# Startup staging order of Wq, Wk, context and Wv loads, and reordering of the FFN chunk pipeline on the scalar, vector and tensor engines

A Trainium2 kernel in raw Bass, reviewed for correctness before it was run.

## The reference

~~~python
import numpy as np
import jax
import jax.numpy as jnp
def _softmax(x, axis=-1):
    return jax.nn.softmax(x, axis=axis)
def _gelu(x):
    return jax.nn.gelu(x, approximate=True)
def _silu(x):
    return jax.nn.silu(x)
def _sigmoid(x):
    return jax.nn.sigmoid(x)
def _layernorm(x, axis=-1, eps=1e-05):
    m = jnp.mean(x, axis=axis, keepdims=True)
    v = jnp.var(x, axis=axis, keepdims=True)
    return (x - m) / jnp.sqrt(v + eps)
def _scatter_add(tgt, idx, src, axis=0):
    return tgt.at[idx].add(src)
def _segment_sum(src, seg, n):
    return jax.ops.segment_sum(src, seg, n)
kernel_name = 'mk_flamingo_gated_d1_seqx_r8_93fcab'
def setup_inputs(seed: int=0):
    np.random.seed(seed)
    _w = jnp.asarray
    def _rec_inputs():
        import jax
        import jax.numpy as jnp
        _rk = jax.random.key(seed)
        x = -0.0003929 + 0.9999 * jax.random.normal(jax.random.fold_in(_rk, 1), (8, 56, 512), jnp.float32)
        _lenS = 56 - jax.random.randint(jax.random.fold_in(_rk, 7), (8,), 0, max(1, 56 // 4) + 1, jnp.int32)
        _lenS2 = 1500 - jax.random.randint(jax.random.fold_in(_rk, 8), (8,), 0, max(1, 1500 // 4) + 1, jnp.int32)
        _ctx_4096P = jax.random.normal(jax.random.fold_in(_rk, 11), (8, 16, 512), jnp.float32)
        _ctx_4096c = jax.random.dirichlet(jax.random.fold_in(_rk, 511), 0.3 * jnp.ones((16,), jnp.float32), (8, 1500))
        _ctx_4096t = jnp.einsum('bsk,bkd->bsd', _ctx_4096c, _ctx_4096P)
        _ctx_4096t = _ctx_4096t * jax.lax.rsqrt(jnp.mean(jnp.square(_ctx_4096t)) + 1e-12) * 0.953939
        ctx_4096 = 2.81802e-05 + 1.00001 * (_ctx_4096t + 0.3 * jax.random.normal(jax.random.fold_in(_rk, 611), (8, 1500, 512), jnp.float32))
        _g = jax.random.normal(jax.random.fold_in(_rk, 9001), (2, 1), jnp.float32)
        _g = jnp.sign(_g) * jnp.maximum(jnp.abs(_g), 1.0) + (_g == 0) * 1.0
        g_xattn = _g[0]
        g_ffn = _g[1]
        return (x, ctx_4096, g_xattn, g_ffn)
    x, ctx_4096, g_xattn, g_ffn = _rec_inputs()
    def _L0_xattn_setup():
        import jax, jax.numpy as jnp
        import numpy as np
        B, S, F = (2, 256, 512)
        HQ, HKV, D = (32, 8, 128)
        REP = HQ // HKV
        key = jax.random.key(seed)
        ks = jax.random.split(key, 6)
        scale = 0.02
        return {'query': jax.random.normal(ks[0], (B, S, F), jnp.float32), 'value': jax.random.normal(ks[1], (B, S, F), jnp.float32), 'wq': jax.random.normal(ks[2], (F, HQ * D), jnp.float32) * scale, 'wk': jax.random.normal(ks[3], (F, HKV * D), jnp.float32) * scale, 'wv': jax.random.normal(ks[4], (F, HKV * D), jnp.float32) * scale, 'wo': jax.random.normal(ks[5], (HQ * D, F), jnp.float32) * scale}
    _L0_xattn_all = _L0_xattn_setup()
    _L0_xattn_in = {k: v for k, v in _L0_xattn_all.items() if k in ('wq', 'wk', 'wv', 'wo')}
    del _L0_xattn_all
    def _L0_ffn_setup():
        import jax, jax.numpy as jnp
        import numpy as np
        LORA_SCALING = 1.0 / 2.0
        def _qlora_linear(x, wq, A, B):
            w = jnp.tile(wq, (1, 4))
            base = x @ w.T
            lora = x @ A.T @ B.T
            return base + lora * LORA_SCALING
        key = jax.random.key(seed)
        ks = jax.random.split(key, 10)
        d, h, r = (512, 1376, 2)
        return {'x': jax.random.normal(ks[0], (16, 1, d), dtype=jnp.float32), 'w1q': jax.random.normal(ks[1], (h, d // 4), dtype=jnp.float32) * 0.02, 'a1': jax.random.normal(ks[2], (r, d), dtype=jnp.float32) * 0.02, 'b1': jax.random.normal(ks[3], (h, r), dtype=jnp.float32) * 0.02, 'w3q': jax.random.normal(ks[4], (h, d // 4), dtype=jnp.float32) * 0.02, 'a3': jax.random.normal(ks[5], (r, d), dtype=jnp.float32) * 0.02, 'b3': jax.random.normal(ks[6], (h, r), dtype=jnp.float32) * 0.02, 'w2q': jax.random.normal(ks[7], (d, h // 4), dtype=jnp.float32) * 0.02, 'a2': jax.random.normal(ks[8], (r, h), dtype=jnp.float32) * 0.02, 'b2': jax.random.normal(ks[9], (d, r), dtype=jnp.float32) * 0.02}
    _L0_ffn_all = _L0_ffn_setup()
    _L0_ffn_in = {k: v for k, v in _L0_ffn_all.items() if k in ('w1q', 'a1', 'b1', 'w3q', 'a3', 'b3', 'w2q', 'a2', 'b2')}
    del _L0_ffn_all
    return {'x': x, 'ctx_4096': ctx_4096, 'g_xattn': g_xattn, 'g_ffn': g_ffn, 'L0_xattn_wq': _L0_xattn_in['wq'], 'L0_xattn_wk': _L0_xattn_in['wk'], 'L0_xattn_wv': _L0_xattn_in['wv'], 'L0_xattn_wo': _L0_xattn_in['wo'], 'L0_ffn_w1q': _L0_ffn_in['w1q'], 'L0_ffn_a1': _L0_ffn_in['a1'], 'L0_ffn_b1': _L0_ffn_in['b1'], 'L0_ffn_w3q': _L0_ffn_in['w3q'], 'L0_ffn_a3': _L0_ffn_in['a3'], 'L0_ffn_b3': _L0_ffn_in['b3'], 'L0_ffn_w2q': _L0_ffn_in['w2q'], 'L0_ffn_a2': _L0_ffn_in['a2'], 'L0_ffn_b2': _L0_ffn_in['b2']}
def reference(x, ctx_4096, g_xattn, g_ffn, L0_xattn_wq, L0_xattn_wk, L0_xattn_wv, L0_xattn_wo, L0_ffn_w1q, L0_ffn_a1, L0_ffn_b1, L0_ffn_w3q, L0_ffn_a3, L0_ffn_b3, L0_ffn_w2q, L0_ffn_a2, L0_ffn_b2):
    import jax
    import jax.numpy as jnp
    def _L0_xattn_ref(query, value, wq, wk, wv, wo):
        import jax, jax.numpy as jnp
        import numpy as np
        B, S, F = (2, 256, 512)
        HQ, HKV, D = (32, 8, 128)
        REP = HQ // HKV
        key = value
        b, tq, _ = query.shape
        tk = key.shape[1]
        q = (query @ wq).reshape(b, tq, HQ, D)
        k = (key @ wk).reshape(b, tk, HKV, D)
        v = (value @ wv).reshape(b, tk, HKV, D)
        k = jnp.repeat(k, REP, axis=2)
        v = jnp.repeat(v, REP, axis=2)
        q = q * (1.0 / jnp.sqrt(jnp.asarray(D, q.dtype)))
        scores = jnp.einsum('bqhd,bkhd->bhqk', q, k)
        probs = jax.nn.softmax(scores, axis=-1)
        out = jnp.einsum('bhqk,bkhd->bqhd', probs, v).reshape(b, tq, HQ * D)
        return out @ wo
    def _L0_ffn_ref(x, w1q, a1, b1, w3q, a3, b3, w2q, a2, b2):
        import jax, jax.numpy as jnp
        import numpy as np
        LORA_SCALING = 1.0 / 2.0
        def _qlora_linear(x, wq, A, B):
            w = jnp.tile(wq, (1, 4))
            base = x @ w.T
            lora = x @ A.T @ B.T
            return base + lora * LORA_SCALING
        gate = jax.nn.silu(_qlora_linear(x, w1q, a1, b1))
        up = _qlora_linear(x, w3q, a3, b3)
        return _qlora_linear(gate * up, w2q, a2, b2)
    x = x + jnp.tanh(g_xattn[0]) * _L0_xattn_ref(_layernorm(x, axis=-1), ctx_4096, L0_xattn_wq, L0_xattn_wk, L0_xattn_wv, L0_xattn_wo)
    x = x + jnp.tanh(g_ffn[0]) * _L0_ffn_ref(_layernorm(x, axis=-1), L0_ffn_w1q, L0_ffn_a1, L0_ffn_b1, L0_ffn_w3q, L0_ffn_a3, L0_ffn_b3, L0_ffn_w2q, L0_ffn_a2, L0_ffn_b2)
    return x
_drawn_inputs = setup_inputs
def setup_inputs(seed=0):
    import zlib
    import numpy as np
    out = dict(_drawn_inputs(seed))
    spreads = {}
    factors = {'L0_xattn_wq': 3.655,
     'L0_xattn_wk': 3.659,
     'L0_ffn_a1': 8.0,
     'L0_ffn_b1': 8.0,
     'L0_ffn_a3': 8.0,
     'L0_ffn_b3': 8.0,
     'L0_ffn_a2': 8.0,
     'L0_ffn_b2': 8.0}
    for name, (base, spread) in spreads.items():
        noise = np.random.default_rng([zlib.crc32(name.encode()), seed]).standard_normal(out[name].shape)
        drawn = base * np.exp(spread * noise) if base else spread * noise
        out[name] = jnp.asarray(drawn.astype(out[name].dtype))
    for name, factor in factors.items():
        out[name] = (out[name] * factor).astype(out[name].dtype)
    return out
~~~

## The kernel before

This version passed the check below.

Parts that the change does not touch are left out, as marked.

~~~python
from contextlib import ExitStack
import concourse.bass as bass
from concourse import mybir
F32 = mybir.dt.float32
F32R = mybir.dt.float32r
ALU = mybir.AluOpType
ACT = mybir.ActivationFunctionType
AX = mybir.AxisListType
B, TQ, F = 8, 56, 512
TK = 1500
HQ, HKV, D = 32, 8, 128
REP = HQ // HKV
HID = 1376
EPS = 1e-5
SCALE = 1.0 / float(D) ** 0.5
LORA = 0.5
NF = F // 128
TOK = B * TQ
TT = 112
NT = TOK // TT
G = 2
PAIRS = HKV // G
GH = HQ // G
QUARTERS = 4
CH = 125
NCH = TK // CH
PCH = (2, 4, 2, 4)
PC0 = tuple(sum(PCH[:q]) for q in range(QUARTERS))
PW = tuple(n * CH for n in PCH)
P0 = tuple(n * CH for n in PC0)
THIRDS = 3
T3 = TK // THIRDS
ROWS = 2 * TQ
CPB = 4
NPT = NCH // CPB
TR = [(h, j) for h in range(2) for j in range(NPT)]
VW = 2 * D
HEADS4 = 4
NG4 = HQ // HEADS4
W4 = NF * HEADS4 * D
HQR = HID // 4
HCUT = [(0, 128), (128, 128), (256, HQR - 256)]
HCH = [(q * HQR + o, n, j) for q in range(4) for j, (o, n) in enumerate(HCUT)]
LN_USES = NF
LN_BANKS = (6, 4, 5, 0, 7)
LN2_ORDER = (NF, *range(NF))
H_BANKS = ((1, 2), (3, 0), (4, 5))
T13_BANK, T2_BANK = 7, 6
Q_USES = HQ
V_USES = NCH
BODY = 2 * V_USES + PAIRS * (QUARTERS + 1)
MAIN0 = LN_USES + Q_USES
END = MAIN0 + G * B * BODY
U_K = {1: V_USES, 2: V_USES + 5, 3: V_USES + 10}
U_O = {0: V_USES + 4, 1: V_USES + 9, 2: 2 * V_USES + 14, 3: 2 * V_USES + 19}
U_V23 = V_USES + 14
U_K0 = U_O[2] + 1
V_BANKS = (6, 7, 3, 4)
L_WK = NG4
L_CTX0 = L_WK + 1
L_WV = L_CTX0 + QUARTERS
L_LOOP = [L_WV + 1]
L_SWITCH = L_LOOP[0] + (B - 1) * QUARTERS
L_LOOP.append(L_SWITCH + QUARTERS + 2)
L_WO = L_LOOP[1] + (B - 1) * QUARTERS
L_FFN = L_WO + NG4
NEXT_BATCH, NEXT_GROUP, LAST = range(3)
def flamingo_kernel(nc, x, ctx, gx, gf, wq, wk, wv, wo, w1, w3, w2, a13, a2, b13, b2, out, q_dram, o_dram):
    es = ExitStack()
    with es:
        def sb(name, shape, dt=F32):
            return es.enter_context(nc.sbuf_tensor(name, shape, dt))
        def sem(name):
            return es.enter_context(nc.semaphore(name))
        stage = sb("stage", [128, 2, W4])
        wk_hi = sb("wk_hi", [128, W4], F32R)
        wk_lo = sb("wk_lo", [128, W4], F32R)
        wv_hi = sb("wv_hi", [128, W4], F32R)
        wv_lo = sb("wv_lo", [128, W4], F32R)
        cx_hi = sb("cx_hi", [128, NF * TK], F32R)
        cx_lo = sb("cx_lo", [128, NF * TK], F32R)
        v_hi = sb("v_hi", [128, NCH * VW], F32R)
        v_lo = sb("v_lo", [128, NCH * VW], F32R)
        k_hi = sb("k_hi", [128, TK], F32R)
        k_lo = sb("k_lo", [128, TK], F32R)
        qo = sb("qo", [128, GH * TOK])
        qs_hi = sb("qs_hi", [128, GH * TQ], F32R)
        qs_lo = sb("qs_lo", [128, GH * TQ], F32R)
# ... lines 89 to 104 left out
        banks = es.enter_context(nc.psum_tensor("banks", [128, 8, 512], F32))
        ring = [banks[:, 6, :], banks[:, 7, :]]
        def w4(t):
            return t[:, 0:W4].rearrange("p (f n) -> p f n", f=NF)
        wkh, wkl, wvh, wvl = w4(wk_hi), w4(wk_lo), w4(wv_hi), w4(wv_lo)
        def part(t, q):
            return t[:, NF * P0[q]:NF * (P0[q] + PW[q])]
        cxh = [part(cx_hi, q).rearrange("p (f t) -> p f t", f=NF) for q in range(QUARTERS)]
# ... lines 113 to 126 left out
        XNW = F + 128
# ... lines 128 to 190 left out
        ffn_step = sem("ffn_step")
        act_ready = sem("act_ready")
        act_hi = sem("act_hi")
        act_split = sem("act_split")
# ... lines 195 to 204 left out
        def first_use(it):
            return it * BODY + (MAIN0 + QUARTERS)
        def head_cols(j):
            return slice(j * HEADS4 * TOK, (j + 1) * HEADS4 * TOK)
        def each_step(eng, body):
            for g in range(G):
                with eng.Fori(0, B - 1) as b:
                    body(b + g * B, g, b, NEXT_BATCH)
                body(g * B + B - 1, g, B - 1, NEXT_GROUP if g == 0 else LAST)
        @block.sync
        def _(sp):
            def load(slot, width, src, rows=128):
                sp.dma_start(stage[0:rows, slot, 0:width], src).then_inc(staged[slot], 16)
            def load_x():
                for t in range(NT):
                    sp.dma_start(x_t[:, t, :], x[t * TT:(t + 1) * TT, :]).then_inc(x_loaded[t], 16)
            def load_next(n, width, src, rows=128):
                sp.wait_ge(split_done, n - 1)
                load(n % 2, width, src, rows)
            def parts(l0, dl, turn_batch):
                for q in range(QUARTERS):
                    sp.wait_ge(split_done, dl + (l0 + q - 1))
                    load((l0 + q) % 2, NF * PW[q], part(turn_batch, q))
            load_x()
            load(0, W4, wq[4])
            load(1, W4, wq[5])
            sp.dma_start(gates[:, 0:1], gx.partition_broadcast(128)).then_inc(small_loaded, 16)
            sp.dma_start(gates[:, 1:2], gf.partition_broadcast(128)).then_inc(small_loaded, 16)
            sp.dma_start(a13_raw[:, :, :], a13).then_inc(small_loaded, 16)
            for k in range(2, NG4):
                load_next(k, W4, wq[(k + 4) % NG4])
                if k < 6:
                    j = k - 2
                    sp.wait_ge(use_done, LN_USES + HEADS4 * (j + 1))
                    sp.dma_start(q_dram[:, head_cols(j)], qo[:, head_cols(j)]).then_inc(q_spilled[j], 16)
            load_next(L_WK, W4, wk[0])
            parts(L_CTX0, 0, ctx[0])
            load_next(L_WV, W4, wv[0])
            for g in range(G):
                with sp.Fori(0, B - 1) as b:
                    parts(L_LOOP[g], b * QUARTERS, ctx[b + 1])
                if g > 0:
                    break
                load_next(L_SWITCH, W4, wk[1])
                load_next(L_SWITCH + 1, NF * PW[0], part(ctx[0], 0))
                def exchange(j):
                    sp.wait_ge(use_done, first_use(B - 1) + U_O[j] + 1)
                    sp.dma_start(o_dram[:, head_cols(j)], qo[:, head_cols(j)]).then_inc(o_spilled[j], 16)
                    sp.wait_ge(q_spilled[j], 16)
                    sp.wait_ge(o_spilled[j], 16)
                    sp.dma_start(qo[:, head_cols(j)], q_dram[:, head_cols(j)]).then_inc(q_loaded[j], 16)
                exchange(0)
                exchange(1)
                for q in range(1, QUARTERS):
                    load_next(L_SWITCH + 1 + q, NF * PW[q], part(ctx[0], q))
                load_next(L_SWITCH + 5, W4, wv[1])
                exchange(2)
                exchange(3)
            for k in range(NG4):
                load_next(L_WO + k, W4, wo[(k + 4) % NG4])
                if 2 <= k < 6:
                    sp.wait_ge(ot_ready, k - 1)
                    sp.dma_start(qo[:, head_cols(k - 2)], o_dram[:, head_cols(k - 2)]).then_inc(o_loaded[k - 2], 16)
            load_x()
            load_next(L_FFN, HID, w1)
            load_next(L_FFN + 1, HID, w3)
            load_next(L_FFN + 2, HID, b13[:, 0, :], 4)
            load_next(L_FFN + 3, HID, b13[:, 1, :], 4)
            load_next(L_FFN + 4, 2 * len(HCH), a2)
            load_next(L_FFN + 5, F, b2, 2)
            load_next(L_FFN + 6, 3 * F, w2)
            for t in range(NT):
                sp.wait_ge(out_ready, t + 1)
                sp.dma_start(out[t * TT:(t + 1) * TT, :], x_t[:, t, :]).then_inc(out_stored, 16)
            sp.wait_ge(out_stored, NT * 16)
            sp.wait_ge(small_loaded, 3 * 16)
        @block.gpsimd
        def _(pool):
            nc.gpsimd.memset(ident[:, :], 0.0).then_inc(ident_zeroed, 1)
            pool.wait_ge(ident_zeroed, 1)
            nc.gpsimd.affine_select(out=ident[:, :], in_=ident[:, :], compare_op=ALU.not_equal, fill=1.0,
                                    base=0, pattern=[[-1, 128]], channel_multiplier=1).then_inc(ident_ready, 1)
            def lo_part(n, slot, width, hi, lo, rows=128):
                pool.wait_ge(split_hi, n + 1)
                nc.gpsimd.tensor_tensor(lo, stage[0:rows, slot, 0:width], hi.bitcast(F32),
                                        ALU.subtract).then_inc(split_done, 1)
            def ctx_lo(n, slot, q):
                lo_part(n, slot, NF * PW[q], part(cx_hi, q), part(cx_lo, q))
            for k in range(NG4):
                lo_part(k, k % 2, W4, wq_hi[k % 2], wq_lo[k % 2])
            lo_part(L_WK, L_WK % 2, W4, wk_hi[:, :], wk_lo[:, :])
            for q in range(QUARTERS):
                ctx_lo(L_CTX0 + q, (L_CTX0 + q) % 2, q)
            lo_part(L_WV, L_WV % 2, W4, wv_hi[:, :], wv_lo[:, :])
            def body(it, g, b, then):
                if then == NEXT_BATCH:
                    for q in range(QUARTERS):
                        ctx_lo(b * QUARTERS + (L_LOOP[g] + q), q % 2, q)
                elif then == NEXT_GROUP:
                    lo_part(L_SWITCH, 0, W4, wk_hi[:, :], wk_lo[:, :])
                    for q in range(QUARTERS):
                        ctx_lo(L_SWITCH + 1 + q, (1 + q) % 2, q)
                    lo_part(L_SWITCH + 5, 1, W4, wv_hi[:, :], wv_lo[:, :])
            each_step(pool, body)
            for k in range(NG4):
                lo_part(L_WO + k, k % 2, W4, wo_hi[k % 2], wo_lo[k % 2])
            lo_part(L_FFN, 0, HID, w1h, w1l)
            lo_part(L_FFN + 1, 1, HID, w3h, w3l)
            lo_part(L_FFN + 2, 0, HID, b1h, b1l, 4)
            lo_part(L_FFN + 3, 1, HID, b3h, b3l, 4)
            lo_part(L_FFN + 4, 0, 2 * len(HCH), a2h, a2l)
            lo_part(L_FFN + 5, 1, F, b2h, b2l, 2)
            lo_part(L_FFN + 6, 0, 3 * F, wk_hi[:, 0:3 * F], wk_lo[:, 0:3 * F])
            for c, (_, n, j) in enumerate(HCH):
                pool.wait_ge(act_ready, c + 1)
                ac = act_t[c % 2][0:n, :]
                if c < 3:
                    nc.gpsimd.tensor_copy(asum[0:n, j, :], ac).then_inc(act_summed, 1)
                else:
                    pool.wait_ge(act_summed, c - 2)
                    nc.gpsimd.tensor_tensor(asum[0:n, j, :], asum[0:n, j, :], ac, ALU.add).then_inc(act_summed, 1)
        @block.scalar
        def _(act):
            copy = ACT.Copy
            def hi_part(l0, width, hi, later=0, rows=128):
                slot = l0 % 2
                act.wait_ge(staged[slot], later * 16 + (l0 // 2 + 1) * 16)
                nc.scalar.activation(hi, stage[0:rows, slot, 0:width], copy).then_inc(split_hi, 1)
            def take(n, dst, src):
                act.wait_ge(use_full, n + 1)
                nc.scalar.activation(dst, src, copy).then_inc(use_hi, 1)
            def layernorm_std(i):
                for t in range(NT):
                    act.wait_ge(var_ready, i * NT + t + 1)
                    nc.scalar.activation(std[0:TT, t:t + 1], std[0:TT, t:t + 1], ACT.Sqrt).then_inc(std_ready, 1)
            layernorm_std(0)
            hi_part(0, W4, wq_hi[0])
            hi_part(1, W4, wq_hi[1])
            for f in range(NF):
                take(f, xT[:, 0, f, :], banks[:, LN_BANKS[f], 0:TOK])
            for k in range(NG4):
                for j in range(HEADS4):
                    n = LN_USES + k * HEADS4 + j
                    if k >= 4 and j == 0:
                        act.wait_ge(q_spilled[k - 4], 16)
                    h = (k % 4) * HEADS4 + j
                    act.wait_ge(use_full, n + 1)
                    nc.scalar.activation(qo[:, h * TOK:(h + 1) * TOK], ring[n % 2][:, 0:TOK], copy,
                                         scale=SCALE).then_inc(use_done, 1)
                if k == NG4 - 2:
                    hi_part(L_WK, W4, wk_hi[:, :])
                    hi_part(L_CTX0, NF * PW[0], part(cx_hi, 0))
                if k == NG4 - 1:
                    for q in range(1, QUARTERS):
                        hi_part(L_CTX0 + q, NF * PW[q], part(cx_hi, q))
                    hi_part(L_WV, W4, wv_hi[:, :])
                if k + 2 < NG4:
                    hi_part(k + 2, W4, wq_hi[k % 2])
            def k_use(n, bank, q):
                take(n, k_hi[:, P0[q]:P0[q] + PW[q]], ring[bank][:, 0:PW[q]])
            def v_use(n, c):
                take(n, vh[0:CH, c, :], banks[0:CH, V_BANKS[c % 4], 0:VW])
            def o_use(n, bank):
                take(n, otmp[:, :], ring[bank][:, 2 * ROWS:4 * ROWS])
            def exp_half(step, h):
                act.wait_ge(max_ready, step * 2 + h + 1)
                nc.scalar.activation(ph[0:ROWS, h, :].rearrange("p (t n) -> p t n", t=THIRDS),
                                     banks[0:ROWS, 3 * h:3 * h + 3, 0:T3], ACT.Exp, bias=negmax[0:ROWS, h:h + 1],
                                     accum_out=psum_row[0:ROWS, h:h + 1]).then_inc(exp_ready, 1)
            def transposed(step):
                for h, j in TR:
                    act.wait_ge(tr_full, step * len(TR) + (h * NPT + j + 1))
                    nc.scalar.activation(
# ... lines 378 to 385 left out
            def split_out(k):
                nc.scalar.activation(ot_hi[k % 2], qo[:, head_cols(k % 4)], copy).then_inc(ot_hi_ready, 1)
            def body(it, g, b, then):
                u = first_use(it)
# ... lines 390 to 393 left out
                for p in range(PAIRS):
                    exp_half(step + p, 0)
                    if p == 3:
                        exp_half(step + p, 1)
                        o_use(u + U_O[2], U_O[2] % 2)
                        if then == LAST:
                            transposed(step + p)
                            split_out(0)
                            o_use(u + U_O[3] - QUARTERS, U_O[3] % 2)
                            return
                    k0 = U_K0 if p == 3 else U_K[p + 1]
                    k_use(u + k0, k0 % 2, 0)
                    if p < 3:
# ... lines 407 to 416 left out
                    if then == NEXT_GROUP:
                        hi_part(L_SWITCH, W4, wk_hi[:, :])
                    for q in range(QUARTERS):
                        for c in range(PC0[q], PC0[q] + PCH[q]):
                            v_use(u + U_V23 + c, c)
                        if then == NEXT_BATCH:
                            hi_part(L_LOOP[g] + q, NF * PW[q], part(cx_hi, q), later=b * 2)
                        elif then == NEXT_GROUP:
                            hi_part(L_SWITCH + 1 + q, NF * PW[q], part(cx_hi, q))
                        elif q in (1, 3):
                            hi_part(L_WO + q // 2, W4, wo_hi[q // 2])
                    if then == NEXT_GROUP:
                        hi_part(L_SWITCH + 5, W4, wv_hi[:, :])
            for q in range(QUARTERS):
                k_use(MAIN0 + q, q % 2, q)
            each_step(act, body)
            act.wait_ge(small_loaded, 3 * 16)
            nc.scalar.activation(tgate[:, :], gates[:, :], ACT.Tanh).then_inc(gate_ready, 1)
            nc.scalar.activation(a13_hi[:, :, :], a13_raw[:, :, :], copy).then_inc(a_hi, 1)
            for k in range(1, NG4):
                if k >= 2:
                    act.wait_ge(blk_used, k - 1)
                    hi_part(L_WO + k, W4, wo_hi[k % 2])
                if k == 3:
                    act.wait_ge(use_done, END)
                if k >= 4:
                    act.wait_ge(o_loaded[k - 4], 16)
                split_out(k)
            hi_part(L_FFN, HID, w1h)
            hi_part(L_FFN + 1, HID, w3h)
            hi_part(L_FFN + 2, HID, b1h, rows=4)
            layernorm_std(1)
            hi_part(L_FFN + 3, HID, b3h, rows=4)
            hi_part(L_FFN + 4, 2 * len(HCH), a2h)
            act.wait_ge(y_full, NT)
            for i, f in enumerate(LN2_ORDER):
                take(END + i, xT[:, 0, f, :], banks[:, LN_BANKS[f], 0:TOK])
            hi_part(L_FFN + 5, F, b2h, rows=2)
            act.wait_ge(t13_full, 1)
            nc.scalar.activation(t13h, banks[0:4, T13_BANK, 0:TOK], copy, scale=LORA).then_inc(t13_hi, 1)
            hi_part(L_FFN + 6, 3 * F, wk_hi[:, 0:3 * F])
            def split_act(c):
                n = HCH[c][1]
                act.wait_ge(act_ready, c + 1)
                if c >= 2:
                    act.wait_ge(down_done, c - 1)
                nc.scalar.activation(acth[c % 2][0:n, :], act_t[c % 2][0:n, :], copy).then_inc(act_hi, 1)
            for c, (_, n, _) in enumerate(HCH):
                act.wait_ge(h_full, c + 1)
                if c >= 2:
                    act.wait_ge(act_ready, c - 1)
                nc.scalar.activation(th_t[c % 2][0:n, :], banks[0:n, H_BANKS[c % 3][0], 0:TOK], ACT.Tanh,
                                     scale=0.5).then_inc(h_tanh, 1)
                if c >= 1:
                    split_act(c - 1)
            split_act(len(HCH) - 1)
            for j, (_, n) in enumerate(HCUT):
                act.wait_ge(act_summed, len(HCH) - 3 + j + 1)
                nc.scalar.activation(ash[0:n, j, :], asum[0:n, j, :], copy).then_inc(as_hi, 1)
            act.wait_ge(down_done, len(HCH))
            nc.scalar.activation(t2h, banks[0:2, T2_BANK, 0:TOK], copy, scale=LORA).then_inc(t2_hi, 1)
        @block.vector
        def _(dve):
            def rest(n, dst, src, hi, skipped=Q_USES):
                dve.wait_ge(use_hi, n + 1 - skipped)
                nc.vector.tensor_tensor(dst, src, hi.bitcast(F32), ALU.subtract).then_inc(use_done, 1)
            def variance(i, t):
                s = t * 3 if i == 0 else NT * 3 + t * 4
                nc.vector.bn_stats(stats[0:TT, t, :], x_t[:, t, :]).then_inc(ln_step, 1)
                dve.wait_ge(ln_step, s + 1)
# ... lines 487 to 494 left out
            def normalise_rows(i, t):
                s = t * 3 if i == 0 else NT * 3 + t * 4
                dve.wait_ge(std_ready, i * NT + t + 1)
                nc.vector.reciprocal(rstd[0:TT, t:t + 1], std[0:TT, t:t + 1]).then_inc(ln_step, 1)
                dve.wait_ge(ln_step, s + 3)
                ins = nc.vector.tensor_scalar(xn_t[:, t, 0:F], x_t[:, t, :], mv[0:TT, t, 0:1], rstd[0:TT, t:t + 1],
                                              ALU.subtract, ALU.mult)
                ins.then_inc(xn_ready if i == 0 else ln_step, 1)
            for t in range(NT):
                dve.wait_ge(x_loaded[t], 16)
# ... lines 505 to 508 left out
            def k_use(n, bank, q):
                c = slice(P0[q], P0[q] + PW[q])
                rest(n, k_lo[:, c], ring[bank][:, 0:PW[q]], k_hi[:, c])
            def v_use(n, c):
                rest(n, vl[0:CH, c, :], banks[0:CH, V_BANKS[c % 4], 0:VW], vh[0:CH, c, :])
            def o_use(n, bank, b, p, skipped=Q_USES):
                dve.wait_ge(use_hi, n + 1 - skipped)
                nc.vector.tensor_tensor(qo3[:, p * REP:(p + 1) * REP, bass.ts(b, TQ)],
                                        ring[bank][:, 0:2 * ROWS].rearrange("p (h t) -> p h t", h=REP),
                                        otmp[:, :].rearrange("p (h t) -> p h t", h=REP),
                                        ALU.add).then_inc(use_done, 1)
            def max_half(step, h):
                dve.wait_ge(score_full, step * 2 + h + 1)
# ... lines 522 to 546 left out
            def body(it, g, b, then):
# ... lines 548 to 552 left out
                for p in range(PAIRS):
# ... lines 554 to 556 left out
                    if p == 3:
                        normalise(step + p, 1)
                        o_use(u + U_O[2], U_O[2] % 2, b, 2)
                        if then == LAST:
# ... lines 561 to 563 left out
                            return
                    k0 = U_K0 if p == 3 else U_K[p + 1]
                    k_use(u + k0, k0 % 2, 0)
                    if p < 3:
# ... lines 568 to 574 left out
                    if p != 2:
                        o_use(u + U_O[p], U_O[p] % 2, b, p)
                        continue
                    for c in range(V_USES):
                        v_use(u + U_V23 + c, c)
            for q in range(QUARTERS):
                k_use(MAIN0 + q, q % 2, q)
            each_step(dve, body)
            dve.wait_ge(a_hi, 1)
            nc.vector.tensor_tensor(a13_lo[:, :, :], a13_raw[:, :, :], a13_hi[:, :, :].bitcast(F32),
                                    ALU.subtract).then_inc(a_ready, 1)
            for k in range(1, NG4):
                split_out(k)
            dve.wait_ge(gate_ready, 1)
# ... lines 589 to 597 left out
                normalise_rows(1, t)
            row_sums(NT - 1)
            for i, f in enumerate(LN2_ORDER):
                rest(END + i, xT[:, 1, f, :], banks[:, LN_BANKS[f], 0:TOK], xT[:, 0, f, :])
            dve.wait_ge(t13_hi, 1)
            nc.vector.scalar_tensor_tensor(t13l, banks[0:4, T13_BANK, 0:TOK], LORA, t13h.bitcast(F32),
                                           ALU.mult, ALU.subtract).then_inc(t13_ready, 1)
            def split_act(c):
                n = HCH[c][1]
                dve.wait_ge(act_hi, c + 1)
                nc.vector.tensor_tensor(actl[c % 2][0:n, :], act_t[c % 2][0:n, :],
                                        acth[c % 2][0:n, :].bitcast(F32), ALU.subtract).then_inc(act_split, 1)
            for c, (_, n, _) in enumerate(HCH):
                th = th_t[c % 2][0:n, :]
                gate, up = (banks[0:n, bank, 0:TOK] for bank in H_BANKS[c % 3])
                dve.wait_ge(h_tanh, c + 1)
                nc.vector.scalar_tensor_tensor(th, th, 1.0, gate, ALU.add, ALU.mult).then_inc(ffn_step, 1)
                dve.wait_ge(ffn_step, c + 1)
                if c >= 2:
                    dve.wait_ge(act_summed, c - 1)
                    dve.wait_ge(act_split, c - 1)
                nc.vector.scalar_tensor_tensor(act_t[c % 2][0:n, :], up, 0.5, th,
                                               ALU.mult, ALU.mult).then_inc(act_ready, 1)
                if c >= 1:
                    split_act(c - 1)
            split_act(len(HCH) - 1)
            for j, (_, n) in enumerate(HCUT):
                dve.wait_ge(as_hi, j + 1)
                nc.vector.tensor_tensor(asl[0:n, j, :], asum[0:n, j, :], ash[0:n, j, :].bitcast(F32),
                                        ALU.subtract).then_inc(as_ready, 1)
            dve.wait_ge(t2_hi, 1)
            nc.vector.scalar_tensor_tensor(t2l, banks[0:2, T2_BANK, 0:TOK], LORA, t2h.bitcast(F32),
                                           ALU.mult, ALU.subtract).then_inc(t2_ready, 1)
            for t in range(NT):
                dve.wait_ge(y2_full, t + 1)
                nc.vector.scalar_tensor_tensor(x_t[:, t, :], banks[0:TT, t, :], tgate[0:TT, 1:2], x_t[:, t, :],
                                               ALU.mult, ALU.add).then_inc(out_ready, 1)
        @block.tensor
        def _(pe):
            def three(dst, ah, al, bh, bl, first, last):
                nc.tensor.matmul(dst, ah, bh, start=first, stop=False)
                nc.tensor.matmul(dst, ah, bl, start=False, stop=False)
                return nc.tensor.matmul(dst, al, bh, start=False, stop=last)
            def bank_free(n):
                pe.wait_ge(use_done, n - 1)
            def transposes(t, order):
                for f in order:
                    ins = nc.tensor.transpose(banks[:, LN_BANKS[f], t * TT:(t + 1) * TT],
                                              xn_t[:, t, f * 128:(f + 1) * 128], ident[0:TT, 0:TT])
                    if t == NT - 1:
                        ins.then_inc(use_full, 1)
            pe.wait_ge(ident_ready, 1)
            for t in range(NT):
                pe.wait_ge(xn_ready, t + 1)
                transposes(t, range(NF))
            pe.wait_ge(use_done, LN_USES)
            for k in range(NG4):
                pe.wait_ge(split_done, k + 1)
                wh, wl = w4(wq_hi[k % 2]), w4(wq_lo[k % 2])
                for j in range(HEADS4):
                    n = LN_USES + k * HEADS4 + j
                    bank_free(n)
                    for f in range(NF):
                        ins = three(ring[n % 2][:, 0:TOK], wh[:, f, j * D:(j + 1) * D], wl[:, f, j * D:(j + 1) * D],
                                    xT[:, 0, f, :], xT[:, 1, f, :], f == 0, f == NF - 1)
                    ins.then_inc(use_full, 1)
            def k_use(n, bank, p, q, after_values=False):
                if after_values:
                    pe.wait_ge(use_done, n - 3)
                else:
                    bank_free(n)
                c = slice(p * D, (p + 1) * D)
                for f in range(NF):
                    ins = three(ring[bank][:, 0:PW[q]], wkh[:, f, c], wkl[:, f, c], cxh[q][:, f, :], cxl[q][:, f, :],
                                f == 0, f == NF - 1)
                ins.then_inc(use_full, 1)
            def v_use(n, s, c):
                if c < 2:
                    bank_free(n)
                elif c >= 4:
                    pe.wait_ge(use_done, n - 3)
                q = max(i for i in range(QUARTERS) if PC0[i] <= c)
                i = slice((c - PC0[q]) * CH, (c - PC0[q] + 1) * CH)
                dst = banks[0:CH, V_BANKS[c % 4], 0:VW]
# ... lines 682 to 685 left out
            def scores(step, p, keys_done, banks_done):
                pe.wait_ge(use_done, keys_done)
                pe.wait_ge(qs_ready, step + 1)
                for h in range(2):
                    if h == 1 and banks_done is not None:
                        pe.wait_ge(use_done, banks_done)
                    r = slice((p * REP + 2 * h) * TQ, (p * REP + 2 * h) * TQ + ROWS)
                    for t in range(THIRDS):
# ... lines 694 to 719 left out
            def body(it, g, b, then):
# ... lines 721 to 724 left out
                for p in range(3):
                    k0 = U_K[p + 1]
                    if p == 0:
                        scores(step, 0, u - 1, u + V_USES)
                    else:
                        scores(step + p, p, u + U_O[p - 1], None)
                    for q in range(3):
                        k_use(u + k0 + q, (k0 + q) % 2, p + 1, q, after_values=(p == 0 and q < 2))
                    transpose_probs(step + p)
                    k_use(u + k0 + 3, (k0 + 3) % 2, p + 1, 3)
# ... lines 735 to 739 left out
                scores(step + 3, 3, u + U_V23, u + U_O[2])
                pe.wait_ge(use_done, u + U_O[2])
                weigh(u + U_O[2], U_O[2] % 2, step + 2, 2)
                if then == LAST:
                    transpose_probs(step + 3)
                    weigh(u + U_O[3] - QUARTERS, U_O[3] % 2, step + 3, 3)
                    return
                for q in range(QUARTERS):
                    if q == 3:
                        transpose_probs(step + 3)
                    if then == NEXT_BATCH:
                        pe.wait_ge(split_done, b * QUARTERS + (L_LOOP[g] + q + 1))
                    else:
                        pe.wait_ge(split_done, L_SWITCH + 1 + q + 1)
                    k_use(u + U_K0 + q, (U_K0 + q) % 2, 0, q)
                if then == NEXT_GROUP:
                    pe.wait_ge(split_done, L_SWITCH + 5 + 1)
                weigh(u + U_O[3], U_O[3] % 2, step + 3, 3)
            for q in range(QUARTERS):
                pe.wait_ge(split_done, L_CTX0 + q + 1)
                k_use(MAIN0 + q, q % 2, 0, q)
            pe.wait_ge(split_done, L_WV + 1)
            each_step(pe, body)
            pe.wait_ge(tr_done, G * B * PAIRS * len(TR))
            def project(k, j, t):
                c = slice(j * TOK + t * TT, j * TOK + (t + 1) * TT)
                wh, wl = w4(wo_hi[k % 2]), w4(wo_lo[k % 2])
                return three(banks[0:TT, t, :], ot_hi[k % 2][:, c], ot_lo[k % 2][:, c], wh[:, j, :], wl[:, j, :],
                             k == 0 and j == 0, k == NG4 - 1 and j == HEADS4 - 1)
            for k in range(NG4 - 1):
                pe.wait_ge(split_done, L_WO + k + 1)
                pe.wait_ge(ot_ready, k + 1)
                for j in range(HEADS4):
                    for t in range(NT):
                        ins = project(k, j, t)
                ins.then_inc(blk_used, 1)
            def turn(t):
                pe.wait_ge(xn_ready, NT + t + 1)
                transposes(t, LN2_ORDER)
            pe.wait_ge(split_done, L_WO + NG4)
            pe.wait_ge(ot_ready, NG4)
            for t in range(NT):
                for j in range(HEADS4):
                    ins = project(NG4 - 1, j, t)
                ins.then_inc(y_full, 1)
                if t == 2:
                    turn(0)
            for t in range(1, NT):
                turn(t)
            def hidden(c):
                at, n, _ = HCH[c]
                hid = slice(at, at + n)
                for bank, wh, wl in zip(H_BANKS[c % 3], (w1h, w3h), (w1l, w3l)):
                    three(banks[0:n, bank, 0:TOK], wh[:, hid], wl[:, hid], xT[:, 0, NF, :], xT[:, 1, NF, :], True, False)
            def lora_up(c):
# ... lines 795 to 798 left out
                ins.then_inc(h_full, 1)
            pe.wait_ge(split_done, L_FFN + 2)
            pe.wait_ge(use_done, END + 1)
            hidden(0)
            pe.wait_ge(a_ready, 1)
            for f in range(NF):
                pe.wait_ge(use_done, END + 2 + f)
                ins = three(banks[0:4, T13_BANK, 0:TOK], a13_hi[:, f, :], a13_lo[:, f, :], xT[:, 0, f, :], xT[:, 1, f, :],
                            f == 0, f == NF - 1)
            ins.then_inc(t13_full, 1)
            def lora_down(c):
                n = HCH[c][1]
                a = slice(2 * c, 2 * c + 2)
                pe.wait_ge(act_split, c + 1)
                three(banks[0:2, T2_BANK, 0:TOK], a2h[0:n, a], a2l[0:n, a], acth[c % 2][0:n, :], actl[c % 2][0:n, :],
                      c == 0, c == len(HCH) - 1).then_inc(down_done, 1)
            for c in range(1, len(HCH)):
                if c >= 3:
                    lora_down(c - 3)
                hidden(c)
                if c == 1:
                    pe.wait_ge(split_done, L_FFN + 5)
                    pe.wait_ge(t13_ready, 1)
                lora_up(c - 1)
            lora_up(len(HCH) - 1)
            lora_down(len(HCH) - 3)
            lora_down(len(HCH) - 2)
            def down(j):
                n = HCUT[j][1]
                pe.wait_ge(as_ready, j + 1)
                for t in range(NT):
                    c = slice(t * TT, (t + 1) * TT)
                    three(banks[0:TT, t, :], ash[0:n, j, c], asl[0:n, j, c], w2h[0:n, j, :], w2l[0:n, j, :],
                          j == 0, False)
            pe.wait_ge(split_done, L_FFN + 7)
            down(0)
            down(1)
# ... lines 836 to 841 left out
def kernel(x, ctx_4096, g_xattn, g_ffn, L0_xattn_wq, L0_xattn_wk, L0_xattn_wv, L0_xattn_wo, L0_ffn_w1q,
# ... lines 843 to 847 left out
    def blocks(w, n):
        w = np.asarray(w)
        return c(w.reshape(NF, 128, n, -1).transpose(2, 1, 0, 3).reshape(n, 128, -1))
    ctx = np.asarray(ctx_4096).reshape(B, TK, NF, 128).transpose(0, 3, 2, 1)
    ctx = np.concatenate([ctx[..., P0[q]:P0[q] + PW[q]].reshape(B, 128, -1) for q in range(QUARTERS)], -1)
    w2t = np.zeros((3 * 128, F), np.float32)
    w2t[:HQR] = np.asarray(L0_ffn_w2q).T
    a2t = np.zeros((128, len(HCH), 2), np.float32)
    for i, (at, n, _) in enumerate(HCH):
        a2t[:n, i] = np.asarray(L0_ffn_a2)[:, at:at + n].T
    b13 = np.zeros((4, 2, HID), np.float32)
    b13[0:2, 0], b13[2:4, 1] = np.asarray(L0_ffn_b1).T, np.asarray(L0_ffn_b3).T
    a13 = np.concatenate([np.asarray(L0_ffn_a1), np.asarray(L0_ffn_a3)], 0)
    arrays = {
        "x": c(np.asarray(x).reshape(TOK, F)),
        "ctx": c(ctx),
        "gx": c(np.asarray(g_xattn)[:1]),
        "gf": c(np.asarray(g_ffn)[:1]),
        "wq": blocks(L0_xattn_wq, NG4),
        "wk": blocks(L0_xattn_wk, G),
        "wv": blocks(L0_xattn_wv, G),
# ... lines 869 to 878 left out
    args = [nc.dram_tensor(n, a.shape, mybir.dt.from_np(a.dtype), kind="ExternalInput").ap() for n, a in arrays.items()]
    out = nc.dram_tensor("out", (TOK, F), F32, kind="ExternalOutput").ap()
    q_dram = nc.dram_tensor("q_dram", (128, GH * TOK), F32).ap()
    o_dram = nc.dram_tensor("o_dram", (128, GH * TOK), F32).ap()
# ... lines 883 to 886 left out
~~~

## The change

The change interleaves the Wk load and the four context quarters with the Wq blocks. Their hi/lo splits then run while the query projection keeps the tensor engine busy. One tuple, `FIRST`, gives the load order, and all engines take their counts from it. In the FFN, the split of chunk c-1 moves ahead of chunk c's tanh and gating, and `hidden(c)` is issued before `lora_down(c - 3)`, so the tensor engine no longer waits for a split before it starts the next hidden matmuls.

~~~diff
--- before.py
+++ after.py
@@ -55,11 +55,13 @@
 U_O = {0: V_USES + 4, 1: V_USES + 9, 2: 2 * V_USES + 14, 3: 2 * V_USES + 19}
 U_V23 = V_USES + 14
 U_K0 = U_O[2] + 1
 V_BANKS = (6, 7, 3, 4)
-L_WK = NG4
-L_CTX0 = L_WK + 1
-L_WV = L_CTX0 + QUARTERS
+FIRST = ("q0", "q1", "q2", "q3", "k", "q4", "c0", "q5", "c1", "q6", "c2", "q7", "c3", "v")
+L_WQ = [FIRST.index(f"q{k}") for k in range(NG4)]
+L_WK = FIRST.index("k")
+L_CTX0 = [FIRST.index(f"c{q}") for q in range(QUARTERS)]
+L_WV = FIRST.index("v")
 L_LOOP = [L_WV + 1]
 L_SWITCH = L_LOOP[0] + (B - 1) * QUARTERS
 L_LOOP.append(L_SWITCH + QUARTERS + 2)
 L_WO = L_LOOP[1] + (B - 1) * QUARTERS
@@ -230,17 +232,24 @@
             load(1, W4, wq[5])
             sp.dma_start(gates[:, 0:1], gx.partition_broadcast(128)).then_inc(small_loaded, 16)
             sp.dma_start(gates[:, 1:2], gf.partition_broadcast(128)).then_inc(small_loaded, 16)
             sp.dma_start(a13_raw[:, :, :], a13).then_inc(small_loaded, 16)
-            for k in range(2, NG4):
-                load_next(k, W4, wq[(k + 4) % NG4])
-                if k < 6:
-                    j = k - 2
-                    sp.wait_ge(use_done, LN_USES + HEADS4 * (j + 1))
-                    sp.dma_start(q_dram[:, head_cols(j)], qo[:, head_cols(j)]).then_inc(q_spilled[j], 16)
-            load_next(L_WK, W4, wk[0])
-            parts(L_CTX0, 0, ctx[0])
-            load_next(L_WV, W4, wv[0])
+            spilled = 0
+            for n, what in enumerate(FIRST):
+                if n < 2:
+                    continue
+                if what[0] == "q":
+                    load_next(n, W4, wq[(int(what[1]) + 4) % NG4])
+                elif what[0] == "c":
+                    q = int(what[1])
+                    load_next(n, NF * PW[q], part(ctx[0], q))
+                else:
+                    load_next(n, W4, wk[0] if what == "k" else wv[0])
+                if n >= L_WK and spilled < 4 and what[0] != "q":
+                    sp.wait_ge(use_done, LN_USES + HEADS4 * (spilled + 1))
+                    sp.dma_start(q_dram[:, head_cols(spilled)],
+                                 qo[:, head_cols(spilled)]).then_inc(q_spilled[spilled], 16)
+                    spilled += 1
             for g in range(G):
                 with sp.Fori(0, B - 1) as b:
                     parts(L_LOOP[g], b * QUARTERS, ctx[b + 1])
                 if g > 0:
@@ -289,14 +298,17 @@
                 nc.gpsimd.tensor_tensor(lo, stage[0:rows, slot, 0:width], hi.bitcast(F32),
                                         ALU.subtract).then_inc(split_done, 1)
             def ctx_lo(n, slot, q):
                 lo_part(n, slot, NF * PW[q], part(cx_hi, q), part(cx_lo, q))
-            for k in range(NG4):
-                lo_part(k, k % 2, W4, wq_hi[k % 2], wq_lo[k % 2])
-            lo_part(L_WK, L_WK % 2, W4, wk_hi[:, :], wk_lo[:, :])
-            for q in range(QUARTERS):
-                ctx_lo(L_CTX0 + q, (L_CTX0 + q) % 2, q)
-            lo_part(L_WV, L_WV % 2, W4, wv_hi[:, :], wv_lo[:, :])
+            for n, what in enumerate(FIRST):
+                if what[0] == "q":
+                    lo_part(n, n % 2, W4, wq_hi[int(what[1]) % 2], wq_lo[int(what[1]) % 2])
+                elif what[0] == "c":
+                    ctx_lo(n, n % 2, int(what[1]))
+                elif what == "k":
+                    lo_part(n, n % 2, W4, wk_hi[:, :], wk_lo[:, :])
+                else:
+                    lo_part(n, n % 2, W4, wv_hi[:, :], wv_lo[:, :])
             def body(it, g, b, then):
                 if then == NEXT_BATCH:
                     for q in range(QUARTERS):
                         ctx_lo(b * QUARTERS + (L_LOOP[g] + q), q % 2, q)
@@ -337,12 +349,12 @@
                 for t in range(NT):
                     act.wait_ge(var_ready, i * NT + t + 1)
                     nc.scalar.activation(std[0:TT, t:t + 1], std[0:TT, t:t + 1], ACT.Sqrt).then_inc(std_ready, 1)
             layernorm_std(0)
-            hi_part(0, W4, wq_hi[0])
-            hi_part(1, W4, wq_hi[1])
+            hi_part(L_WQ[0], W4, wq_hi[0])
             for f in range(NF):
                 take(f, xT[:, 0, f, :], banks[:, LN_BANKS[f], 0:TOK])
+            hi_part(L_WQ[1], W4, wq_hi[1])
             for k in range(NG4):
                 for j in range(HEADS4):
                     n = LN_USES + k * HEADS4 + j
                     if k >= 4 and j == 0:
@@ -350,17 +362,16 @@
                     h = (k % 4) * HEADS4 + j
                     act.wait_ge(use_full, n + 1)
                     nc.scalar.activation(qo[:, h * TOK:(h + 1) * TOK], ring[n % 2][:, 0:TOK], copy,
                                          scale=SCALE).then_inc(use_done, 1)
-                if k == NG4 - 2:
+                if k + 2 < NG4:
+                    hi_part(L_WQ[k + 2], W4, wq_hi[k % 2])
+                if k == 1:
                     hi_part(L_WK, W4, wk_hi[:, :])
-                    hi_part(L_CTX0, NF * PW[0], part(cx_hi, 0))
-                if k == NG4 - 1:
-                    for q in range(1, QUARTERS):
-                        hi_part(L_CTX0 + q, NF * PW[q], part(cx_hi, q))
+                elif 2 <= k < 2 + QUARTERS:
+                    hi_part(L_CTX0[k - 2], NF * PW[k - 2], part(cx_hi, k - 2))
+                elif k == NG4 - 1:
                     hi_part(L_WV, W4, wv_hi[:, :])
-                if k + 2 < NG4:
-                    hi_part(k + 2, W4, wq_hi[k % 2])
             def k_use(n, bank, q):
                 take(n, k_hi[:, P0[q]:P0[q] + PW[q]], ring[bank][:, 0:PW[q]])
             def v_use(n, c):
                 take(n, vh[0:CH, c, :], banks[0:CH, V_BANKS[c % 4], 0:VW])
@@ -461,15 +472,15 @@
                 if c >= 2:
                     act.wait_ge(down_done, c - 1)
                 nc.scalar.activation(acth[c % 2][0:n, :], act_t[c % 2][0:n, :], copy).then_inc(act_hi, 1)
             for c, (_, n, _) in enumerate(HCH):
+                if c >= 1:
+                    split_act(c - 1)
                 act.wait_ge(h_full, c + 1)
                 if c >= 2:
                     act.wait_ge(act_ready, c - 1)
                 nc.scalar.activation(th_t[c % 2][0:n, :], banks[0:n, H_BANKS[c % 3][0], 0:TOK], ACT.Tanh,
                                      scale=0.5).then_inc(h_tanh, 1)
-                if c >= 1:
-                    split_act(c - 1)
             split_act(len(HCH) - 1)
             for j, (_, n) in enumerate(HCUT):
                 act.wait_ge(act_summed, len(HCH) - 3 + j + 1)
                 nc.scalar.activation(ash[0:n, j, :], asum[0:n, j, :], copy).then_inc(as_hi, 1)
@@ -609,18 +620,18 @@
                                         acth[c % 2][0:n, :].bitcast(F32), ALU.subtract).then_inc(act_split, 1)
             for c, (_, n, _) in enumerate(HCH):
                 th = th_t[c % 2][0:n, :]
                 gate, up = (banks[0:n, bank, 0:TOK] for bank in H_BANKS[c % 3])
+                if c >= 1:
+                    split_act(c - 1)
                 dve.wait_ge(h_tanh, c + 1)
                 nc.vector.scalar_tensor_tensor(th, th, 1.0, gate, ALU.add, ALU.mult).then_inc(ffn_step, 1)
                 dve.wait_ge(ffn_step, c + 1)
                 if c >= 2:
                     dve.wait_ge(act_summed, c - 1)
                     dve.wait_ge(act_split, c - 1)
                 nc.vector.scalar_tensor_tensor(act_t[c % 2][0:n, :], up, 0.5, th,
                                                ALU.mult, ALU.mult).then_inc(act_ready, 1)
-                if c >= 1:
-                    split_act(c - 1)
             split_act(len(HCH) - 1)
             for j, (_, n) in enumerate(HCUT):
                 dve.wait_ge(as_hi, j + 1)
                 nc.vector.tensor_tensor(asl[0:n, j, :], asum[0:n, j, :], ash[0:n, j, :].bitcast(F32),
@@ -651,9 +662,9 @@
                 pe.wait_ge(xn_ready, t + 1)
                 transposes(t, range(NF))
             pe.wait_ge(use_done, LN_USES)
             for k in range(NG4):
-                pe.wait_ge(split_done, k + 1)
+                pe.wait_ge(split_done, L_WQ[k] + 1)
                 wh, wl = w4(wq_hi[k % 2]), w4(wq_lo[k % 2])
                 for j in range(HEADS4):
                     n = LN_USES + k * HEADS4 + j
                     bank_free(n)
@@ -755,9 +766,9 @@
                 if then == NEXT_GROUP:
                     pe.wait_ge(split_done, L_SWITCH + 5 + 1)
                 weigh(u + U_O[3], U_O[3] % 2, step + 3, 3)
             for q in range(QUARTERS):
-                pe.wait_ge(split_done, L_CTX0 + q + 1)
+                pe.wait_ge(split_done, L_CTX0[q] + 1)
                 k_use(MAIN0 + q, q % 2, 0, q)
             pe.wait_ge(split_done, L_WV + 1)
             each_step(pe, body)
             pe.wait_ge(tr_done, G * B * PAIRS * len(TR))
@@ -813,10 +824,12 @@
                 three(banks[0:2, T2_BANK, 0:TOK], a2h[0:n, a], a2l[0:n, a], acth[c % 2][0:n, :], actl[c % 2][0:n, :],
                       c == 0, c == len(HCH) - 1).then_inc(down_done, 1)
             for c in range(1, len(HCH)):
                 if c >= 3:
+                    pe.wait_ge(act_ready, c - 2)
+                hidden(c)
+                if c >= 3:
                     lora_down(c - 3)
-                hidden(c)
                 if c == 1:
                     pe.wait_ge(split_done, L_FFN + 5)
                     pe.wait_ge(t13_ready, 1)
                 lora_up(c - 1)
~~~

## The check

The check is the build for the chip, then a run in the instruction-level simulator with its race detector on. The run must end, and the outputs must be finite and agree with the reference within bounds. The ways it can end:

A. it passes
B. a data race: two accesses to the same memory (SBUF, PSUM or DRAM) that nothing orders, a PSUM bank conflict among them
C. a semaphore race: a wait that different increments can meet, or an increment or clear that is not ordered with a wait and can change what the wait sees
D. deadlock or hang: instructions wait on each other for ever, whether the build finds the cycle, the simulator stops, or the run times out
E. NaN or inf turns up in an output or on the way
F. wrong values: finite, but they differ from the reference by more than the check allows
G. a read of memory that was never written or still holds another tile's data, or an access out of bounds
H. the build refuses the kernel: no space, an operand or instruction that the hardware rules do not allow, or a check of the builder such as low-precision accumulation
I. the chip stops the program with an error

## The review, before the run

**Load numbering.** `FIRST` gives q = 0,1,2,3,5,7,9,11, k = 4, c = 6,8,10,12 and v = 13. `L_WV` stays 13, so `L_LOOP` and every later index are unchanged. The scalar engine's `hi_part` calls run 0; 1; 2; 3,4; 5,6; 7,8; 9,10; 11,12; 13. That is strictly ascending, as the in-order `split_hi` count and the Pool loop require.

**Stage slots.** Load n waits for `split_done` n-1, so split n-2, the last user of slot n%2, is finished. Each `staged` semaphore has one DMA in flight, and `(l0 // 2 + 1) * 16` matches the order. The widest context part is 2000 columns, inside W4 = 2048.

**Wq double buffer.** `hi_part(L_WQ[k + 2], W4, wq_hi[k % 2])` follows the `use_full` waits for all four heads of block k. The Pool's lo write waits on `split_hi`. The PE waits for `L_WQ[k] + 1` = 1,2,3,4,6,8,10,12. Each is produced after block k-2 without needing block k. The block mapping `(k + 4) % NG4` is preserved.

**Query spills.** They follow loads 4, 6, 8 and 10 and wait for `use_done` LN_USES + 4, 8, 12, 16, which mark blocks 0 to 3. The scalar engine overwrites those columns at k = 4..7 after `q_spilled[k - 4]`. The load each spill follows already implies the awaited block, so no cycle forms. Load 13 needs splits 0..11, the last of which follows block 5.

**First keys.** The PE waits for `L_CTX0[q] + 1` = 7, 9, 11, 13. The first also covers Wk (split 4). `bank_free` and the handover of `use_done` from scalar to vector engine are unchanged. Values wait for 14.

**FFN banks.** `hidden(c)` reuses the banks of chunk c-3. `pe.wait_ge(act_ready, c - 2)` waits for that chunk's second vector operation, which read `up`. That operation follows `ffn_step`, hence the gate read, and `h_tanh`, hence the scalar read. This replaces the ordering once given by `act_split` inside `lora_down`. T2 stays in bank 6, outside `H_BANKS`.

**FFN waits.** At iteration c, scalar `split_act(c-1)` needs `act_ready` c and, from c = 3, `down_done` c-2. The latter comes from `lora_down(c-3)` at PE step c, which needs `act_split` c-2, made at vector iteration c-2. `tanh(c)` needs `h_full` c+1 from PE step c+1. That step needs `act_ready` c-1 and `act_split` c-1, both already produced. Final `split_act(11)` needs `down_done` 10, given by `lora_down(9)` after the loop. No cycle.

**FFN buffers.** `th_t` is protected by `act_ready` c-1. `act_t` is protected by `act_summed` and `act_split` c-1, and by `act_hi` before that split. `acth` is protected by `down_done`, and `actl` transitively through `act_hi`.

**Least trusted.** The storage behind `wq_hi`, `wq_lo` and `xT` is not shown, and SBUF is tight enough that they probably alias main-loop buffers. Wk is now written after block 1 (formerly 6), and context after blocks 2 to 5 (formerly 6 and 7). Both would race if Wq or xT lived in `wk_*` or `cx_*`.

The old order already wrote Wk and context part 0 while block 7 read xT and `wq[1]`, which clears those pairs only. Wv alone is still held until block 7, although k = 6 has room. That points to Wq sharing Wv or V storage. `wo_hi` is written right after value quarters 1 and 3, which suggests the context halves, and it bears a different name from `wq_hi`. These are inferences, not proof.

Numerics and shapes are unchanged.

A 77%, B 14%, C 1%, D 3%, E 0.5%, F 2%, G 1%, H 1%, I 0.5%.

Forecast: A.

## The result

The version passed the check.

## Which parts matter

Each of these was run through the same check:

- the change without its part at lines 621 to 655 (from `if c >= 1:`) of the kernel before: failed with a data race ("RaceCondition: Single-core race (core 0) / READ(v_lo) without proper synchronization with prior op WRITE(v_lo) which is Pool instruction #13, but this READ is only synchronized with Pool instructions through #12. / Prior Instruction I-281 :  PL TensorTensor wait:S[split_hi]>=6 out=[dt.float32r@v_lo_set:[[3072, 128], [1, 2048]]] in=[dt.float32@stage_set+2048:[[4096, 128], [1, 2048]], dt.float32@v_hi_set:[[3072, 128], [1, 2048]]] op=AluOpType.subtract  update:S[split_done]++1")

## Why

The run with a part left out decides the riskiest place. Under the new order the split of Wq block k no longer has number k from block 4 on, so the tensor engine's wait had to change with it.

`FIRST` puts "k" at index 4 and "q4" at index 5. The new line `pe.wait_ge(split_done, L_WQ[k] + 1)` waits for 1, 2, 3, 4, 6, 8, 10, 12. The old line `pe.wait_ge(split_done, k + 1)` would wait for 5, 6, 7, 8 in blocks 4 to 7. For block 4, a count of 5 covers q0 to q3 and Wk, but not q4.

The run without lines 621 to 655 kept that old wait and failed with a race on `v_lo`. The unordered writer is a Pool subtract with `wait:S[split_hi]>=6`. `lo_part` waits for n + 1, so n is 5, which is q4. Its input `stage_set+2048` is slot 1, which is 5 % 2. The read was ordered with Pool only through #12, one short of #13.

The same message shows where the block lives. The q4 split writes `wq_lo[4 % 2]`, and the tool names that memory `v_lo_set`, with `v_hi_set` as the hi operand. The even Wq buffer is therefore V storage. This explains why Wk and the context quarters could be written early without touching that buffer. V itself is written only after block 7: the scalar engine's `take` waits for `use_full`, and the tensor engine reaches those uses after the projection in its own order.

The other consumers follow the same table. First keys wait for `L_CTX0[q] + 1` = 7, 9, 11, 13, and the first of these also covers Wk's split at index 4. Values wait for `L_WV + 1` = 14. The scalar calls run 0; 1; 2; 3, 4; 5, 6; 7, 8; 9, 10; 11, 12; 13, matching the Pool loop. A swap of two of these calls could make `split_hi` announce a buffer not yet written (not run).

Stage slots hold because `load_next` waits for `split_done` n - 1, so split n - 2, the slot's last user, is done. Spills 0 to 3 follow loads 4, 6, 8 and 10 and wait for `use_done` of blocks 0 to 3. The scalar engine overwrites those columns only after `q_spilled[k - 4]`.

In the FFN, `hidden(c)` now precedes `lora_down(c - 3)`, whose `act_split` wait used to protect the banks of chunk c - 3. The new `pe.wait_ge(act_ready, c - 2)` takes that role. The vector engine's second operation, which reads `up`, raises `act_ready`. It follows the `gate` read through `ffn_step` and the scalar read through `h_tanh`. Without that wait nothing shown would order the tensor engine's write after those reads (not run).

The waits close without a cycle. At iteration c the scalar `split_act(c - 1)` needs `down_done` c - 2, from `lora_down(c - 3)` at tensor step c. That needs `act_split` c - 2, which the vector engine makes at its iteration c - 2.

Not settled: the left-out range spans the removal of the old vector `split_act(c - 1)` call (the inserted call lies above the range) as well as the projection wait, and the race reported concerns the wait. Whether the vector reordering is needed by itself is not run. The storage of the odd Wq buffer and of `xT` is not shown; only the pass speaks for it.

## On a chip

The PSUM skill page says that two engines on one bank and quadrant at once raise an error on the chip, so the `act_ready` wait before `hidden(c)` matters there too; the code orders those accesses. Whether the new order is faster, and how the F32R hi/lo products round on silicon, is left open; nothing shown measures either.

## The review in hindsight

The forecast was right. The deciding steps were the listing of the `FIRST` indices against every consumer, with the tensor engine's waits "1,2,3,4,6,8,10,12", and the replacement of the old `act_split` ordering by `act_ready`. The first of these is what the run with a part left out confirms: the old count falls one split short at block 4.

The review put its largest doubt, B at 14%, on the unseen storage of Wq and `xT`. Its inference "That points to Wq sharing Wv or V storage" is borne out for the even buffer by `v_lo_set` and `v_hi_set` in the tool message. It rightly called this inference and not proof.

One gap is real but small. The review listed the projection waits as correct without saying what the old `k + 1` would do under the new order, although block 4 waiting for 5 while q4 is split 5 is the plainest slip this change could make. Its guess about where `wo_hi` lives remains untested.

## What to carry to other kernels

When a change interleaves streams that share one completion count, recompute each consumer's threshold from the item's new position in the order. A wait left at the old index can be short by a single item; here that was a race in the run that kept it. Tensors under different names may share memory, so check reordered writes against the storage and not the name. When a PSUM write is moved ahead of a wait that also guarded its bank, find the wait that now guards it, since the PSUM skill page makes an overlap on the same bank and quadrant an error on the chip.
